# A change to a kernel

A Trainium2 kernel in raw Bass. Each change is traced through the code before it is run; then its result is given, and at the end why.

## The inputs

The reference program's inputs, by name, type and shape:

~~~text
x: float32 [64, 128, 256]
ctx_1024: float32 [64, 128, 256]
g_xattn: float32 [2]
g_ffn: float32 [2]
L0_xattn_W_qkv: float32 [256, 768]
L0_xattn_W_proj: float32 [256, 256]
L0_xattn_b_proj: float32 [256]
L0_ffn_router_w: float32 [8, 256]
L0_ffn_w1: float32 [8, 256, 1024]
L0_ffn_b1: float32 [8, 1024]
L0_ffn_w2: float32 [8, 1024, 256]
L0_ffn_b2: float32 [8, 256]
L1_xattn_wq: float32 [256, 256]
L1_xattn_wk: float32 [256, 256]
L1_xattn_wv: float32 [256, 256]
L1_xattn_wo: float32 [256, 256]
L1_ffn_gate_W: float32 [256, 4]
L1_ffn_gate_b: float32 [4]
L1_ffn_W1: float32 [4, 256, 256]
L1_ffn_b1: float32 [4, 256]
L1_ffn_g1: float32 [4, 256]
L1_ffn_be1: float32 [4, 256]
L1_ffn_W2: float32 [4, 256, 256]
L1_ffn_b2: float32 [4, 256]
L1_ffn_g2: float32 [4, 256]
L1_ffn_be2: float32 [4, 256]
~~~

## The kernel

This version passes the check below. Parts that the changes do not touch are left out, as marked.

~~~python
from contextlib import ExitStack
import concourse.bass as bass
from concourse import mybir
P = 128
ALU = mybir.AluOpType
ACT = mybir.ActivationFunctionType
AX_X = mybir.AxisListType.X
F32 = mybir.dt.float32
F32R = mybir.dt.float32r
BF16 = mybir.dt.bfloat16
I32 = mybir.dt.int32
U32 = mybir.dt.uint32
LN_EPS = 1e-5
class At:
    def __init__(self, pair, off, span=2):
        if isinstance(pair, int):
            pair, off = 0, span * pair + off
        self.pair, self.off, self.span = pair, off, span
    def __add__(self, n):
        return At(self.pair, self.off + n, self.span)
    def __sub__(self, n):
        return At(self.pair, self.off - n, self.span)
    @property
    def known(self):
        return isinstance(self.pair, int)
    @property
    def begun(self):
        return not self.known or self.off >= 0
    @property
    def at_edge(self):
        return self.known and self.off >= 0
    @property
    def parity(self):
        return self.off % 2
    def times(self, n, plus=0):
        return self.pair * (self.span * n) + (self.off * n + plus)
    def ring(self, count, n, plus=0):
        assert self.known or self.span % count == 0
        return self.pair * (self.span // count * n) + ((self.off // count) * n + plus)
    def within(self, count):
        return not self.known or 0 <= self.off < count
class Signal:
    def __init__(self, sem, per=1, base=0):
        self.sem, self.per, self.base = sem, per, base
    def after(self, batches):
        return Signal(self.sem, self.per, self.base + batches * self.per)
    def of(self, b):
        return self.sem
    def at(self, b, nth=None):
        return b.times(self.per, self.base + (self.per if nth is None else nth))
# ... lines 51 to 55 left out
    def of(self, b):
        return self.sems[b.off % len(self.sems)]
    def at(self, b):
        return b.ring(len(self.sems), 16 * self.per, self.base + 16 * self.per)
def run_steps(eng, count, lead, tail, warm, step, span=2, start=None):
# ... lines 61 to 65 left out
    last = (count - lead) // span * span
    for s in range(-lead if start is None else start, first):
        step(At(0, s, span))
    with eng.Fori(first // span, last // span) as turn:
        for n in range(span):
            step(At(turn, n, span))
    for s in range(last, count + tail):
        step(At(0, s, span))
def flamingo_gated(nc, x, ctx_in, consts, gates, wq, wk, wv, wp, b_proj, router, w1_0, b1_0, w2_0, b2_0,
                   gate_w, gate_w_first, w1_1, w1_first_1, b2_1, g1_1, be1_1, w2_1, g2_1, be2_1, out):
    B, S, D = x.shape
    C = D // P
    H = 16
    DH = D // H
# ... lines 80 to 89 left out
    E1 = w1_1.shape[2]
    SOFT = float(DH) ** -0.5
# ... lines 92 to 101 stand in the diff
    F_AFTER = 67
    FIRST_WEIGHTS, FIRST_SPLIT, SPLIT_PARTS = 1, 5, 8
    assert E0 * CAP // P % ZERO_PARTS == 0
    es = ExitStack()
    with es:
        def sb(name, shape, dt=F32):
            return es.enter_context(nc.sbuf_tensor(name, shape, dt))
# ... lines 109 to 114 left out
        x1_d = nc.dram_tensor("x1_d", (B, S, D), F32, kind="Internal").ap()
# ... lines 116 to 119 left out
        ps = es.enter_context(nc.psum_tensor("ps", [P, 8, 512], F32))
        scores = ps[:, 0:4, :]
        b4, b5, b6, b7 = (ps[:, n, :] for n in (4, 5, 6, 7))
        cst = sb("cst", [P, consts.shape[1]])
# ... lines 124 to 134 left out
        at = 288
# ... lines 136 to 138 left out
        ones_r = sb("ones_r", [P, P], F32R)
        tri = sb("tri", [P, P], BF16)
        ones_bf = sb("ones_bf", [P, P], BF16)
        g_in = sb("g_in", [P, 4])
        g_t = sb("g_t", [P, 4])
# ... lines 144 to 150 stand in the diff
        onehot = sb("onehot", [P, CH + 1, E0], BF16)
        slot_all = sb("slot_all", [P, B], I32)
        wgt_all = sb("wgt_all", [P, B])
        w_q = sb("w_q", [P, C, D])
        w_k = sb("w_k", [P, C, D])
        wk_lo = sb("wk_lo", [P, C, D], F32R)
        wk_hi = sb("wk_hi", [P, C, D], F32R)
        w_vp = sb("w_vp", [P, C, D])
        wv_hi = sb("wv_hi", [P, C, D], F32R)
        wv_lo = sb("wv_lo", [P, C, D], F32R)
        wp_hi = sb("wp_hi", [P, C, D], F32R)
        wp_lo = sb("wp_lo", [P, C, D], F32R)
        bp_g = sb("bp_g", [P, D])
        w_r = sb("w_r", [P, C, E0])
# ... lines 165 to 171 stand in the diff
        y_in = psb("y_in", [P, 4, D])
        slot_in = psb("slot_in", [P, 4, 1], I32)
        rows8 = psb("rows8", [P, 8, D])
        x2 = xh2 = rows8
        st1 = psb("st1", [P, 6])
        mv1 = psb("mv1", [P, 2])
        rs1 = psb("rs1", [P, 2])
        xh = psb("xh", [P, D])
        x_t = psb("x_t", [P, C, P])
        x2_t = psb("x2_t", [P, C, P])
        q_in = psb("q_in", [P, 4, 2, P])
        k_in = psb("k_in", [P, 2, 2, 2, P])
        q_r = psb("q_r", [P, 2, 2, P], F32R)
        qm = psb("qm", [P, 2, 2, 2, P])
        km_r = psb("km_r", [P, 2, 2, 2, P], F32R)
        prob_t = psb("prob_t", [P, H, P])
        o_pad = psb("o_pad", [P, 4, P])
        rden = psb("rden", [P, H])
        o_n = psb("o_n", [P, H, DH])
# ... lines 191 to 193 left out
        x1 = psb("x1", [P, 4, D])
# ... lines 195 to 321 left out
        attention = signals(
            "", {},
            dict(slot_read=1, x2_done=1, n1_stats=2, n1_rstd=2, xh_done=1, x_turned=1, x_t_done=1, q_done=1, q_out=2, k_done=1, k_out=1, c_hi_done=1, c_lo_done=1,
                 km_done=1, qm_done=1, v_done=1, v_out=1, s1_done=1, max_done=1, max_turned=1, nmax_done=1, s2_done=1, exp_done=1,
                 av_done=1, o_pad_done=1, o1_done=1, o_norm=2, o2_done=1, o_t_done=2, o_lo_done=1, pr_done=1, res_biased=1, x1_done=1,
# ... lines 327 to 366 left out
        def row(t, b):
            if b.known:
                return t[b.off]
            return t[bass.ds(b.times(1), 1)].rearrange("a p n -> p (a n)")
        block = es.enter_context(nc.Block())
        @block.sync
        def _(sp):
# ... lines 374 to 397 left out
            def layer1_weights():
                sp.wait_ge(s_padded, 3)
                for dst, src in ((w1f, w1_1), (w2f, w2_1), (gw_in, gate_w), (gw_first, gate_w_first), (w1_first, w1_first_1), (b2_raw, b2_1), (g1_in, g1_1),
                                 (be1_in, be1_1), (g2_in, g2_1), (be2_in, be2_1)):
                    sp.dma_start(dst[0:E1] if dst is be2_in else dst[:], src).then_inc(s_fw, 16)
            def attention_weights(n):
                for dst, src in ((w_q, wq), (w_k, wk), (w_vp, wv)):
                    sp.dma_start(dst[:], src[n]).then_inc(s_w[n], 16)
            def fstep(s):
                b = s + 4
                if b.within(B):
                    if (b - 8).begun:
                        sp.wait_ge(f["summed"].of(b - 8), f["summed"].at(b - 8))
                    if s.known and s.off < B + TAIL[1] - F_AFTER:
                        sp.wait_ge(y1["x1_stored"].of(b), y1["x1_stored"].at(b))
                    sp.dma_start(x3[:, b.off % 8, :], row(x3_d, b)).then_inc(f["x3_came"].of(b), 16)
                b = s - 4
                if b.within(B):
                    sp.wait_ge(f["mix"].of(b), f["mix"].at(b))
                    sp.dma_start(row(out, b), x4[:, b.parity, :]).then_inc(f["x4_stored"].of(b), 16)
            for n in range(2):
# ... lines 419 to 421 left out
                if n == 0:
                    sp.dma_start(bp_g[:], b_proj).then_inc(s_bp, 16)
                x_src = x if n == 0 else x1_d
                dst_d = x1_d if n == 0 else x3_d
                def step(s):
                    if n == 0 and s.known and s.off == FIRST_WEIGHTS:
# ... lines 428 to 439 stand in the diff
                            sp.wait_ge(y["c_lo_done"].of(e - 3), y["c_lo_done"].at(e - 3))
                        for t in range(2):
                            b = e + t
                            sp.dma_start(c_t[:, e.off // 2 % 2, :, t, :], row(ctx_in, b).rearrange("p (c k) -> p c k", c=C))\
                                .then_inc(y["c_came"].of(b), 16)
                    b = s - 5
                    if b.within(B):
                        sp.wait_ge(y["x1_done"].of(b), y["x1_done"].at(b))
                        sp.dma_start(row(dst_d, b), x1[:, b.off % 4, :]).then_inc(y["x1_stored"].of(b), 16)
# ... lines 449 to 457 left out
                    if n == 1 and s.known and s.off >= F_AFTER - 4:
                        fstep(At(0, s.off - F_AFTER))
# ... lines 460 to 463 left out
                for b in range(B - 4, B):
                    sp.wait_ge(y["x1_stored"].of(At(0, b)), y["x1_stored"].at(At(0, b)))
                if n == 0:
                    for b in range(B - 8, B):
                        sp.wait_ge(sy[0]["scattered"].of(At(0, b)), sy[0]["scattered"].at(At(0, b)))
# ... lines 469 to 497 left out
        def _(pool):
# ... lines 499 to 505 left out
            def fstep(s):
# ... lines 507 to 539 left out
                if b.within(B):
# ... lines 541 to 543 left out
                    nc.gpsimd.tensor_tensor(u2s[:], u2g[:, b.parity, 0:2, :], u2g[:, b.parity, 2:4, :], ALU.add).then_inc(f["halved"].sem, 1)
                b = s - 2
                if b.within(B):
                    pool.wait_ge(f["halved"].of(b), f["halved"].at(b))
                    nc.gpsimd.tensor_tensor(u2t[:], u2s[:, 0, :], u2s[:, 1, :], ALU.add).then_inc(f["summed"].sem, 1)
                    pool.wait_ge(f["summed"].of(b), f["summed"].at(b, 1))
                    nc.gpsimd.tensor_tensor(rest[:, b.parity, :], u2t[:], x3[:, b.off % 8, :], ALU.add).then_inc(f["summed"].sem, 1)
                b = s - 3
                if b.within(B):
# ... lines 553 to 556 left out
                    nc.gpsimd.tensor_tensor(x4[:, b.parity, :], rest[:, b.parity, :], mixed[:, b.parity, :], ALU.add).then_inc(f["mix"].sem, 1)
            for n in range(2):
                y = sy[n]
                def masked(dst, src):
                    return nc.gpsimd.tensor_tensor(dst, src.unsqueeze(2).to_broadcast([P, 2, 2, P]),
                                                   head_mask.unsqueeze(1).unsqueeze(3).to_broadcast([P, 2, 2, P]), ALU.mult)
                def rstd(stats, mv, rs, steps, b):
                    pool.wait_ge(stats.of(b), stats.at(b))
                    if (b - 1).begun:
                        pool.wait_ge(steps.of(b - 1), steps.at(b - 1))
                    nc.gpsimd.tensor_tensor(rs[:, 0:1], mv[:, 1:2], eps, ALU.add).then_inc(steps.sem, 1)
# ... lines 568 to 574 stand in the diff
                        rstd(y["n1_stats"], mv1, rs1, y["n1_rstd"], b)
                    b = s - 5
                    if n == 0 and b.within(B):
# ... lines 578 to 584 stand in the diff
                        nc.gpsimd.tensor_copy(slot_in[:, b.off % 4, :], token(slot_all, b)).then_inc(y["slot_read"].sem, 1)
                        pool.wait_ge(y["slot_read"].of(b), y["slot_read"].at(b))
# ... lines 587 to 592 left out
                    b = s - 1
                    if n == 0 and b.within(B):
# ... lines 595 to 601 stand in the diff
                        pool.wait_ge(y["o_t_done"].of(b), y["o_t_done"].at(b))
                        if (b - 2).begun:
                            pool.wait_ge(y["pr_done"].of(b - 2), y["pr_done"].at(b - 2))
                        nc.gpsimd.tensor_tensor(o_lo[:, b.parity], o_t[:, b.parity], o_hi[:, b.parity], ALU.subtract)\
                            .then_inc(y["o_lo_done"].sem, 1)
                    b = s
                    if b.within(B):
                        if (b - 2).begun:
                            pool.wait_ge(y["s1_done"].of(b - 2), y["s1_done"].at(b - 2))
                        pool.wait_ge(y["k_out"].of(b), y["k_out"].at(b))
                        masked(km_r[:, b.parity], k_in[:, b.off // 2 % 2, :, b.off % 2, :]).then_inc(y["km_done"].sem, 1)
                        if (b - 2).begun:
                            pool.wait_ge(y["s2_done"].of(b - 2), y["s2_done"].at(b - 2))
                        pool.wait_ge(y["q_out"].of(b), y["q_out"].at(b, 1))
                        masked(qm[:, b.parity], q_in[:, b.off % 4]).then_inc(y["qm_done"].sem, 1)
                    e = s + 2
                    if e.off % 2 == 0 and e.within(B):
                        r = e.off // 2 % 3
                        pool.wait_ge(y["c_hi_done"].of(e + 1), y["c_hi_done"].at(e + 1))
                        nc.gpsimd.tensor_tensor(c_lo[:, r], c_t[:, e.off // 2 % 2], c_hi[:, r], ALU.subtract)\
                            .then_inc(y["c_lo_done"].sem, 2)
# ... lines 623 to 644 left out
        def _(act):
# ... lines 646 to 650 left out
            def fstep(s):
# ... lines 652 to 683 left out
                if b.within(B):
# ... lines 685 to 687 left out
                    nc.scalar.activation(gw8_t[0:E1, b.parity, :], ps[0:E1, 1, 0:P], ACT.Copy).then_inc(f["gw_t_done"].sem, 1)
# ... lines 689 to 699 left out
            for n in range(2):
                y = sy[n]
                act.wait_ge(s_w[n], 48)
# ... lines 703 to 723 stand in the diff
                            act.wait_ge(y["q_done"].of(b - 1), y["q_done"].at(b - 1))
                        nc.scalar.activation(x_t[:].rearrange("p a k -> p (a k)"), b7[:, P:P + D], ACT.Copy)\
                            .then_inc(y["x_t_done"].sem, 1)
                    b = s - 4
                    if b.within(B):
# ... lines 729 to 733 left out
                        nc.scalar.activation(o_t[:, b.parity].rearrange("p a k -> p (a k)"), b4[:, 0:D], ACT.Copy).then_inc(y["o_t_done"].sem, 1)
                        nc.scalar.activation(o_hi[:, b.parity].rearrange("p a k -> p (a k)"), b4[:, 0:D], ACT.Copy).then_inc(y["o_t_done"].sem, 1)
                    b = s - 3
                    if b.within(B):
                        act.wait_ge(y["av_done"].of(b), y["av_done"].at(b))
# ... lines 739 to 744 stand in the diff
                        act.wait_ge(y["c_came"].of(e), y["c_came"].at(e))
                        act.wait_ge(y["c_came"].of(e + 1), y["c_came"].at(e + 1))
                        if (e - 5).begun:
                            act.wait_ge(y["v_done"].of(e - 5), y["v_done"].at(e - 5))
                        nc.scalar.activation(c_hi[:, r].rearrange("p c t k -> p (c t k)"),
                                             c_t[:, e.off // 2 % 2].rearrange("p c t k -> p (c t k)"), ACT.Copy).then_inc(y["c_hi_done"].sem, 2)
                    b = s - 6
                    if n == 0 and b.within(B):
                        act.wait_ge(y["x2_turned"].of(b), y["x2_turned"].at(b))
# ... lines 754 to 769 stand in the diff
                        if (b - 1).begun:
                            act.wait_ge(y["av_done"].of(b - 1), y["av_done"].at(b - 1))
                        nc.scalar.activation(prob_t[:].rearrange("p a k -> p (a k)"), scores.rearrange("p a k -> p (a k)"),
# ... lines 773 to 781 left out
                    if n == 0 and s.known and FIRST_SPLIT <= s.off < FIRST_SPLIT + SPLIT_PARTS:
                        k = s.off - FIRST_SPLIT
                        cols = slice(k * 4096 // SPLIT_PARTS, (k + 1) * 4096 // SPLIT_PARTS)
                        act.wait_ge(z["w_came"].of(At(0, 0)), z["w_came"].at(At(0, 0)))
                        nc.scalar.activation(w_hl[:, 0, 0, cols], w_raw0[:, cols], ACT.Copy)\
                            .then_inc(s_first_hi if k < SPLIT_PARTS - 1 else z["wh_done"].sem, 1 if k < SPLIT_PARTS - 1 else PARTS)
                    if n == 1 and s.off == LAST_SPLIT:
                        act.wait_ge(s_fw, 16 * 10)
                        nc.scalar.activation(be2_in[0:E1], be2_in[0:E1], ACT.Copy, scale=g_t[0:E1, 3:4]).then_inc(s_fset, 1)
                    if n == 1 and s.off == LAST_SPLIT + 12:
                        act.wait_ge(s_fset2, 8)
                        nc.scalar.activation(w1_hi[:, 0], w1f[:, 0], ACT.Copy).then_inc(s_fset, 1)
                    if n == 1 and s.off == LAST_SPLIT + 13:
                        act.wait_ge(s_fset2, 9)
                        nc.scalar.activation(w1_hi[:, 1], w1f[:, 1], ACT.Copy).then_inc(s_fset, 1)
                        nc.scalar.activation(gw_hl[:, :, 0, :], gw_in[:], ACT.Copy).then_inc(s_fset, 1)
# ... lines 798 to 851 left out
        def _(pe):
# ... lines 853 to 855 left out
            def fstep(s):
# ... lines 857 to 865 left out
                if b.within(B):
# ... lines 867 to 869 left out
                    for half in range(2):
                        dst = ps[:, 2 + half, :]
                        two = slice(2 * half, 2 * half + 2)
# ... lines 873 to 938 left out
            for n in range(2):
# ... lines 940 to 955 left out
                    mm.then_inc(y["s2_done"].sem, 1)
                def max_scores(b):
# ... lines 958 to 970 left out
                    mm.then_inc(y["s1_done"].sem, 1)
                def step(s):
# ... lines 973 to 983 left out
                    if b.within(B):
                        p = b.parity
                        pe.wait_ge(y["v_out"].of(b), y["v_out"].at(b))
                        pe.wait_ge(y["exp_done"].of(b), y["exp_done"].at(b))
                        if (b - 2).begun:
                            pe.wait_ge(y["x1_done"].of(b - 2), y["x1_done"].at(b - 2))
                        elif (b - 1).begun:
                            pe.wait_ge(y["o_pad_done"].of(b - 1), y["o_pad_done"].at(b - 1))
# ... lines 992 to 998 stand in the diff
                    if n == 0 and b.within(B):
                        pe.wait_ge(y["xh2_done"].of(b), y["xh2_done"].at(b))
                        if (b + 2).within(B):
                            pe.wait_ge(y["o_t_done"].of(b + 2), y["o_t_done"].at(b + 2))
# ... lines 1003 to 1025 stand in the diff
                    b = s - 2
                    if b.within(B):
                        pe.wait_ge(y["nmax_done"].of(b), y["nmax_done"].at(b))
                        scores_turned(b)
                    b = s - 3
                    if b.within(B):
# ... lines 1032 to 1034 left out
                        elif (b - 1).begun:
# ... lines 1036 to 1039 left out
                    if n == 0:
                        counts = (s - 10).off % CH == 0 and (s - 10).within(B)
                        routes = (s - 6).within(B)
                        if (counts or routes) and not (s - 3).within(B):
                            if (s - 5).within(B):
                                pe.wait_ge(y["x1_done"].of(s - 5), y["x1_done"].at(s - 5))
                            else:
                                pe.wait_ge(y["lg_read"].of(s - 7), y["lg_read"].at(s - 7))
                        if counts:
                            c = chunk(s - 10)
                            pe.wait_ge(y["top_steps"].of(c), y["top_steps"].at(c))
                            pe.matmul(b6[:, 272:272 + 5 * E0], tri[:], onehot[:].rearrange("p t e -> p (t e)"),
                                      start=True, stop=False, skip_group_check=True)
                            for j in range(CH):
                                mm = pe.matmul(b6[:, 272 + (j + 1) * E0:272 + 5 * E0], ones_bf[:],
# ... lines 1055 to 1057 left out
                        if routes:
                            b = s - 6
                            pe.wait_ge(y["x2_t_done"].of(b), y["x2_t_done"].at(b))
                            for c in range(C):
# ... lines 1062 to 1070 stand in the diff
                            mm = pe.transpose(b7[:, (1 + c) * P:(2 + c) * P], xh[:, c * P:(c + 1) * P], ident)
                        mm.then_inc(y["x_turned"].sem, 1)
                    b = s - 4
                    if b.within(B):
                        pe.wait_ge(y["o_lo_done"].of(b), y["o_lo_done"].at(b))
                        if not (b + 1).within(B):
                            pe.wait_ge(y["x1_done"].of(b - 1), y["x1_done"].at(b - 1))
                        if b.known and b.off == 0:
                            pe.wait_ge(s_wp[n], 3)
                        for c in range(C):
                            for ot, w in ((o_hi, wp_hi), (o_hi, wp_lo), (o_lo, wp_hi)):
# ... lines 1082 to 1110 stand in the diff
                        pe.wait_ge(y["exp_done"].of(At(0, B - 1)), y["exp_done"].at(At(0, B - 1)))
                    if n == 1 and s.known and s.off >= F_AFTER - 4:
                        fstep(At(0, s.off - F_AFTER))
                run_steps(pe, B, LEAD, TAIL[n], WARM, step, None)
                if n == 0:
# ... lines 1116 to 1124 left out
                    turn(At(0, 0))
                    for n_g in range(NH):
                        g = At(0, n_g)
# ... lines 1128 to 1160 left out
        def _(dve):
# ... lines 1162 to 1184 left out
            def out_of_psum(b, half):
                if (b - 2).begun:
                    dve.wait_ge(f["halved"].of(b - 2), f["halved"].at(b - 2))
                two = slice(2 * half, 2 * half + 2)
                nc.vector.tensor_tensor(u2g[:, b.parity, two, :].rearrange("p e n -> p (e n)"), ps[:, 6 + half, :],
                                        g2_in[:, two, :].rearrange("p e n -> p (e n)"), ALU.mult).then_inc(f["u_done"].sem, 1)
            def fstep(s):
# ... lines 1192 to 1249 left out
                if b.within(B):
# ... lines 1251 to 1253 left out
                    nc.vector.bn_stats(fst[:], x3[:, b.off % 8, :]).then_inc(f["st"].sem, 1)
# ... lines 1255 to 1259 left out
                    nc.vector.tensor_scalar(fmv[:, 1:2], fmv[:, 1:2], eps, None, ALU.add).then_inc(f["st"].sem, 1)
                    nc.vector.tensor_scalar(fmv[:, 0:1], fmv[:, 0:1], -1.0, None, ALU.mult).then_inc(f["st"].sem, 1)
# ... lines 1262 to 1268 left out
            for n in range(2):
                y = sy[n]
                dve.wait_ge(s_wv[n], 2)
                nc.vector.tensor_tensor(wv_lo[:], w_vp[:], wv_hi[:], ALU.subtract).then_inc(s_wv[n], 1)
                nc.vector.tensor_tensor(wk_lo[:], w_k[:], wk_hi[:], ALU.subtract).then_inc(s_wv[n], 1)
                def step(s):
                    b = s - 1
                    if b.within(B):
                        if (b - 2).begun:
                            dve.wait_ge(y["max_turned"].of(b - 2), y["max_turned"].at(b - 2))
# ... lines 1279 to 1291 stand in the diff
                        dve.wait_ge(y["n2_rstd"].of(b), y["n2_rstd"].at(b))
                        if (b - 8).begun:
                            dve.wait_ge(y["scattered"].of(b - 8), y["scattered"].at(b - 8))
                        nc.vector.tensor_scalar(xh2[:, b.off % 8, :], x1[:, b.off % 4, :], mv2[:, 0:1], rs2[:, 1:2], ALU.subtract, ALU.mult)\
                            .then_inc(y["xh2_done"].sem, 1)
                    b = s - 1
                    if b.within(B):
                        dve.wait_ge(y["max_turned"].of(b), y["max_turned"].at(b))
                        if (b - 2).begun:
                            dve.wait_ge(y["s2_done"].of(b - 2), y["s2_done"].at(b - 2))
                        nc.vector.tensor_tensor(nmax_x[:, b.parity], b7[:, 0:P].unsqueeze(1).to_broadcast([P, 4, P]),
                                                row_mask.unsqueeze(2).to_broadcast([P, 4, P]), ALU.mult).then_inc(y["nmax_done"].sem, 1)
                    b = s - 12
                    if n == 0 and b.off % CH == 0 and b.within(B):
# ... lines 1306 to 1309 left out
                        nc.vector.tensor_scalar(posc[:], pos[:], float(CAP), -1.0, ALU.min, ALU.add).then_inc(st.sem, 1)
# ... lines 1311 to 1313 left out
                        nc.vector.tensor_scalar(far[:], kept[:], -FAR, FAR, ALU.mult, ALU.add).then_inc(st.sem, 1)
                        nc.vector.tensor_tensor(slot_f[:], ecap[:], posc[:], ALU.add).then_inc(st.sem, 1)
                        dve.wait_ge(st.of(c), st.at(c, 7))
                        nc.vector.scalar_tensor_tensor(out=token(wgt_all, b, CH), in0=p8[:], scalar=g_t[:, 2:3], in1=kept[:],
                                                       op0=ALU.mult, op1=ALU.mult).then_inc(st.sem, 1)
                        dve.wait_ge(st.of(c), st.at(c, 9))
                        nc.vector.tensor_copy(token(slot_all, b, CH), slot_f[:]).then_inc(st.sem, 1)
                        nc.vector.tensor_tensor(slot_s[:, c.parity, :], slot_f[:], far[:], ALU.add).then_inc(st.sem, 1)
                        dve.wait_ge(st.of(c), st.at(c, 12))
                    b = s - 11
                    if n == 0 and b.off % CH == 0 and b.within(B):
# ... lines 1325 to 1327 left out
                        nc.vector.tensor_tensor(cumsel[:], cum[:], onehot[:, 0:CH, :], ALU.mult).then_inc(st.sem, 1)
                        dve.wait_ge(st.of(c), st.at(c, 1))
                        nc.vector.tensor_reduce(pos[:], cumsel[:], AX_X, ALU.add).then_inc(st.sem, 1)
# ... lines 1331 to 1344 stand in the diff
                        nc.vector.bn_aggr(mv1[:], st1[:]).then_inc(y["n1_stats"].sem, 1)
                    b = s - 3
                    if b.within(B):
# ... lines 1348 to 1351 left out
                        nc.vector.reciprocal(rden[:].unsqueeze(2), o_q[:, :, DH:DH + 1]).then_inc(y["o_norm"].sem, 1)
                        dve.wait_ge(y["o_norm"].of(b), y["o_norm"].at(b, 1))
                        nc.vector.tensor_tensor(o_n[:], o_q[:, :, 0:DH], rden[:].unsqueeze(2).to_broadcast([P, H, DH]), ALU.mult)\
# ... lines 1355 to 1358 left out
                    if n == 0 and b.off % CH == 0 and b.within(B):
# ... lines 1360 to 1363 left out
                        nc.vector.tensor_tensor(cum[:], b6[:, 272:272 + CH * E0].rearrange("p (t e) -> p t e", e=E0),
                                                base[:].unsqueeze(1).to_broadcast([P, CH, E0]), ALU.add).then_inc(y["cum_read"].sem, 1)
                        dve.wait_ge(y["cum_read"].of(c), y["cum_read"].at(c, 1))
                        nc.vector.tensor_tensor(base[:], b6[:, 272 + CH * E0:272 + 5 * E0], base[:], ALU.add).then_inc(y["cum_read"].sem, 1)
                    b = s - 6
                    if n == 0 and b.within(B):
                        dve.wait_ge(y["lg_done"].of(b), y["lg_done"].at(b))
                        nc.vector.tensor_copy(lg[:, b.off % CH, :], b6[:, 256:256 + E0]).then_inc(y["lg_read"].sem, 1)
                    b = s - 4
                    if b.within(B):
                        dve.wait_ge(y["pr_done"].of(b), y["pr_done"].at(b))
                        if n == 0:
# ... lines 1376 to 1389 stand in the diff
                        nc.vector.bn_stats(st2[:], x1[:, b.off % 4, :]).then_inc(y["n2_stats"].sem, 1)
                        dve.wait_ge(y["n2_stats"].of(b), y["n2_stats"].at(b, 1))
# ... lines 1392 to 1395 left out
                    if n == 0 and b.off % CH == 0 and b.within(B):
# ... lines 1397 to 1403 left out
                        nc.vector.tensor_tensor(diff[:], lg[:], top[:].unsqueeze(2).to_broadcast([P, CH, E0]), ALU.subtract).then_inc(st.sem, 1)
                        dve.wait_ge(st.of(c), st.at(c, 2))
                        nc.vector.scalar_tensor_tensor(out=firsts[:], in0=diff[:], scalar=0.0,
                                                       in1=rev_e.unsqueeze(1).to_broadcast([P, CH, E0]),
                                                       op0=ALU.is_ge, op1=ALU.mult).then_inc(st.sem, 1)
# ... lines 1409 to 1591 left out
    B = i["x"].shape[0]
# ... lines 1593 to 1643 left out
~~~

## The check

Each version is built for the chip and then run in the instruction-level simulator with its race detector on. The run must end, and the outputs must be finite and agree with the reference within bounds. A version can fail by a data race, a semaphore race, a deadlock, NaN or inf, wrong values, a read of memory that it has not written, or a refusal by the build. The simulator fills memory that was never written with NaN and refuses most reads of bytes that still belong to an earlier tile.

## Change 1, to the kernel above

~~~diff
--- before.py
+++ after.py
@@ -92,10 +92,10 @@
     HP = 4
     FAR = float(1 << 20)
     assert S == P and C == 2 and DH == 16 and CAP % G == 0 and B % 8 == 0
-    LEAD, TAIL, WARM, SPAN = 4, (13, 6), 16, 8
+    LEAD, TAIL, WARM, SPAN = 5, (13, 6), 16, 8
     CH = 4
-    ATTENTION_WORDS = 20480
-    QK_AT, PROB_AT = 9998, 14606
+    ATTENTION_WORDS = 21504
+    QK_AT, PROB_AT = 11022, 15630
     PARTS = 4
     ZERO_PARTS = 12
     LAST_WEIGHTS, LAST_SPLIT = 2, 7
@@ -144,7 +144,7 @@
         zeros = sb("zeros", [P, D])
         pool_tick = sb("pool_tick", [1, 1])
         dve_tick = sb("dve_tick", [1, 1])
-        v_aug = sb("v_aug", [P, 2, H, 32])
+        v_aug = sb("v_aug", [P, 4, H, 32])
         nmax = sb("nmax", [P, 2, 4, 32])
         nmax_x = sb("nmax_x", [P, 2, 4, P], F32R)
         base = sb("base", [P, E0])
@@ -165,7 +165,7 @@
         phase = es.enter_context(ExitStack())
         def psb(name, shape, dt=F32):
             return phase.enter_context(nc.sbuf_tensor(name, shape, dt))
-        x_in = psb("x_in", [P, 8, D])
+        x_in = psb("x_in", [P, 12, D])
         c_t = psb("c_t", [P, 2, C, 2, P])
         c_lo = psb("c_lo", [P, 3, C, 2, P], F32R)
         c_hi = psb("c_hi", [P, 3, C, 2, P], F32R)
@@ -428,12 +428,12 @@
                         weights(At(0, 0))
                     if n == 1 and s.known and s.off == LAST_WEIGHTS:
                         layer1_weights()
-                    b = s + 3
+                    b = s + 4
                     if b.within(B):
                         free = y["x1_done"] if n == 0 else y["x2_done"]
-                        if (b - 8).begun:
-                            sp.wait_ge(free.of(b - 8), free.at(b - 8))
-                        sp.dma_start(x_in[:, b.off % 8, :], row(x_src, b)).then_inc(y["x_came"].of(b), 16)
+                        if (b - 12).begun:
+                            sp.wait_ge(free.of(b - 12), free.at(b - 12))
+                        sp.dma_start(x_in[:, b.off % 12, :], row(x_src, b)).then_inc(y["x_came"].of(b), 16)
                     e = s + 3
                     if e.off % 2 == 0 and e.within(B):
                         if (e - 3).begun:
@@ -568,7 +568,7 @@
                     pool.wait_ge(steps.of(b), steps.at(b, 1))
                     nc.gpsimd.tensor_tensor(rs[:, 1:2], rs[:, 0:1], neg_half, ALU.pow).then_inc(steps.sem, 1)
                 def step(s):
-                    b = s + 1
+                    b = s + 2
                     if b.within(B):
                         if (b - 1).begun:
                             pool.wait_ge(y["xh_done"].of(b - 1), y["xh_done"].at(b - 1))
@@ -578,7 +578,7 @@
                         if (b - 1).begun:
                             pool.wait_ge(y["xh2_done"].of(b - 1), y["xh2_done"].at(b - 1))
                         rstd(y["n2_stats"], mv2, rs2, y["n2_rstd"], b)
-                    b = s + 4
+                    b = s + 5
                     if n == 1 and b.within(B):
                         if (b - 4).begun:
                             pool.wait_ge(y["x2_done"].of(b - 4), y["x2_done"].at(b - 4))
@@ -595,7 +595,7 @@
                         pool.wait_ge(y["xh_done"].of(b), y["xh_done"].at(b))
                         if b.known and b.off == 0:
                             pool.wait_ge(s_bias, 1)
-                        nc.gpsimd.tensor_tensor(x_in[:, b.off % 8, :], x_in[:, b.off % 8, :], bp_g[:], ALU.add)\
+                        nc.gpsimd.tensor_tensor(x_in[:, b.off % 12, :], x_in[:, b.off % 12, :], bp_g[:], ALU.add)\
                             .then_inc(y["res_biased"].sem, 1)
                     b = s - 4
                     if b.within(B):
@@ -703,21 +703,17 @@
                 nc.scalar.activation(wk_hi[:], w_k[:], ACT.Copy).then_inc(s_wv[n], 1)
                 nc.scalar.activation(wv_hi[:], w_vp[:], ACT.Copy).then_inc(s_wv[n], 1)
                 def step(s):
-                    e = s
-                    if e.off % 2 == 0 and e.within(B):
-                        act.wait_ge(y["k_done"].of(e + 1), y["k_done"].at(e + 1))
-                        if (e - 3).begun:
-                            act.wait_ge(y["s2_done"].of(e - 3), y["s2_done"].at(e - 3))
-                            act.wait_ge(y["km_done"].of(e - 3), y["km_done"].at(e - 3))
-                        nc.scalar.activation(k_in[:, e.off // 2 % 2].rearrange("p m t k -> p (m t k)"), b5, ACT.Copy).then_inc(y["k_out"].sem, 2)
-                    e = s - 3
-                    if e.off % 2 == 0 and e.within(B):
-                        act.wait_ge(y["v_done"].of(e + 1), y["v_done"].at(e + 1))
-                        if (e - 1).begun:
-                            act.wait_ge(y["av_done"].of(e - 1), y["av_done"].at(e - 1))
-                        nc.scalar.activation(v_aug[:, :, :, 0:DH], b5.rearrange("p (t h d) -> p t h d", t=2, h=H),
-                                             ACT.Copy).then_inc(y["v_out"].sem, 2)
                     b = s
+                    if b.within(B):
+                        act.wait_ge(y["q_done"].of(b), y["q_done"].at(b))
+                        if (b - 4).begun:
+                            act.wait_ge(y["qm_done"].of(b - 4), y["qm_done"].at(b - 4))
+                        nc.scalar.activation(q_in[:, b.off % 4].rearrange("p a k -> p (a k)"), b5[:, 0:2 * P], ACT.Copy).then_inc(y["q_out"].sem, 1)
+                        if (b - 2).begun:
+                            act.wait_ge(y["s1_done"].of(b - 2), y["s1_done"].at(b - 2))
+                        nc.scalar.activation(q_r[:, b.parity].rearrange("p a k -> p (a k)"), b5[:, 0:2 * P], ACT.Copy)\
+                            .then_inc(y["q_out"].sem, 1)
+                    b = s + 1
                     if b.within(B):
                         act.wait_ge(y["x_turned"].of(b), y["x_turned"].at(b))
                         if (b - 1).begun:
@@ -739,6 +735,21 @@
                         if (b - 1).begun:
                             act.wait_ge(y["o1_done"].of(b - 1), y["o1_done"].at(b - 1))
                         nc.scalar.activation(o_pad[:].rearrange("p a k -> p (a k)"), b6, ACT.Copy).then_inc(y["o_pad_done"].sem, 1)
+                    e = s
+                    if e.off % 2 == 0 and e.within(B):
+                        act.wait_ge(y["k_done"].of(e + 1), y["k_done"].at(e + 1))
+                        if (e - 3).begun:
+                            act.wait_ge(y["s2_done"].of(e - 3), y["s2_done"].at(e - 3))
+                            act.wait_ge(y["km_done"].of(e - 3), y["km_done"].at(e - 3))
+                        nc.scalar.activation(k_in[:, e.off // 2 % 2].rearrange("p m t k -> p (m t k)"), b5, ACT.Copy).then_inc(y["k_out"].sem, 2)
+                    e = s - 1
+                    if e.off % 2 == 0 and e.within(B):
+                        act.wait_ge(y["v_done"].of(e + 1), y["v_done"].at(e + 1))
+                        if (e - 3).begun:
+                            act.wait_ge(y["av_done"].of(e - 3), y["av_done"].at(e - 3))
+                        two = slice(2 * (e.off // 2 % 2), 2 * (e.off // 2 % 2) + 2)
+                        nc.scalar.activation(v_aug[:, two, :, 0:DH], b5.rearrange("p (t h d) -> p t h d", t=2, h=H),
+                                             ACT.Copy).then_inc(y["v_out"].sem, 2)
                     e = s + 2
                     if e.off % 2 == 0 and e.within(B):
                         r = e.off // 2 % 3
@@ -754,16 +765,6 @@
                         if (b - 1).begun:
                             act.wait_ge(y["lg_done"].of(b - 1), y["lg_done"].at(b - 1))
                         nc.scalar.activation(x2_t[:].rearrange("p a k -> p (a k)"), b4[:, 0:D], ACT.Copy).then_inc(y["x2_t_done"].sem, 1)
-                    b = s
-                    if b.within(B):
-                        act.wait_ge(y["q_done"].of(b), y["q_done"].at(b))
-                        if (b - 4).begun:
-                            act.wait_ge(y["qm_done"].of(b - 4), y["qm_done"].at(b - 4))
-                        nc.scalar.activation(q_in[:, b.off % 4].rearrange("p a k -> p (a k)"), b5[:, 0:2 * P], ACT.Copy).then_inc(y["q_out"].sem, 1)
-                        if (b - 2).begun:
-                            act.wait_ge(y["s1_done"].of(b - 2), y["s1_done"].at(b - 2))
-                        nc.scalar.activation(q_r[:, b.parity].rearrange("p a k -> p (a k)"), b5[:, 0:2 * P], ACT.Copy)\
-                            .then_inc(y["q_out"].sem, 1)
                     b = s - 2
                     if b.within(B):
                         act.wait_ge(y["s2_done"].of(b), y["s2_done"].at(b))
@@ -992,7 +993,7 @@
                         for r in range(H):
                             j, g = r // 4, r % 4
                             h = 8 * (g // 2) + 2 * j + g % 2
-                            mm = pe.matmul(b6[32 * g:32 * g + 32, j * P:(j + 1) * P], v_aug[:, p, h, :], prob_t[:, r, :],
+                            mm = pe.matmul(b6[32 * g:32 * g + 32, j * P:(j + 1) * P], v_aug[:, b.off % 4, h, :], prob_t[:, r, :],
                                            start=True, stop=True, tile_position=(0, 32 * g))
                         mm.then_inc(y["av_done"].sem, 1)
                     b = s - 6
@@ -1003,23 +1004,33 @@
                         for c in range(C):
                             mm = pe.transpose(b4[:, c * P:(c + 1) * P], xh2[:, b.off % 8, c * P:(c + 1) * P], ident)
                         mm.then_inc(y["x2_turned"].sem, 1)
-                    b = s
-                    if b.within(B):
-                        pe.wait_ge(y["x_t_done"].of(b), y["x_t_done"].at(b))
-                        if b.off % 2 == 0:
-                            pe.wait_ge(y["k_out"].of(b + 1), y["k_out"].at(b + 1))
-                        elif (b - 2).begun:
-                            pe.wait_ge(y["v_out"].of(b - 2), y["v_out"].at(b - 2))
-                        else:
-                            pe.wait_ge(y["q_out"].of(b - 1), y["q_out"].at(b - 1))
+                    if s.within(B):
+                        pe.wait_ge(y["q_out"].of(s), y["q_out"].at(s))
+                    e = s
+                    if e.off % 2 == 0 and e.within(B):
+                        r = e.off // 2 % 3
+                        pe.wait_ge(y["c_lo_done"].of(e + 1), y["c_lo_done"].at(e + 1))
                         for m in range(C):
                             for c in range(C):
-                                mm = pe.matmul(b5[:, m * P:(m + 1) * P], w_q[:, c, m * P:(m + 1) * P], x_t[:, c, :],
-                                               start=(c == 0), stop=(c == C - 1))
-                        mm.then_inc(y["q_done"].sem, 1)
+                                for w, ct in ((wk_hi, c_hi), (wk_hi, c_lo), (wk_lo, c_hi)):
+                                    mm = pe.matmul(b5[:, m * 2 * P:(m + 1) * 2 * P], w[:, c, m * P:(m + 1) * P],
+                                                   ct[:, r, c].rearrange("p t k -> p (t k)"),
+                                                   start=(c == 0 and w is wk_hi and ct is c_hi), stop=(c == C - 1 and w is wk_lo))
+                            mm.then_inc(y["k_done"].sem, 1)
+                    e = s - 1
+                    if e.off % 2 == 0 and e.within(B):
+                        r = e.off // 2 % 3
+                        for t in range(2):
+                            for c in range(C):
+                                for ct, w in ((c_hi, wv_hi), (c_hi, wv_lo), (c_lo, wv_hi)):
+                                    mm = pe.matmul(b5[:, t * D:(t + 1) * D], ct[:, r, c, t, :], w[:, c, :],
+                                                   start=(c == 0 and ct is c_hi and w is wv_hi), stop=(c == C - 1 and ct is c_lo))
+                            mm.then_inc(y["v_done"].sem, 1)
                     b = s - 1
                     if b.within(B):
                         pe.wait_ge(y["max_done"].of(b), y["max_done"].at(b))
+                        if (b + 2).within(B):
+                            pe.wait_ge(y["x_t_done"].of(b + 2), y["x_t_done"].at(b + 2))
                         if not (b + 1).within(B):
                             pe.wait_ge(y["nmax_done"].of(b - 1), y["nmax_done"].at(b - 1))
                         pe.transpose(b7[:, 0:P], nmax[:, b.parity].rearrange("p j r -> p (j r)"), ident).then_inc(y["max_turned"].sem, 1)
@@ -1062,9 +1073,11 @@
                                 mm = pe.matmul(b6[:, 256:256 + E0], x2_t[:, c, :], w_r[:, c, :],
                                                start=(c == 0), stop=(c == C - 1))
                             mm.then_inc(y["lg_done"].sem, 1)
-                    b = s + 1
+                    b = s + 2
                     if b.within(B):
                         pe.wait_ge(y["xh_done"].of(b), y["xh_done"].at(b))
+                        if (b - 1).begun:
+                            pe.wait_ge(y["x_t_done"].of(b - 1), y["x_t_done"].at(b - 1))
                         if (b - 2).begun:
                             pe.wait_ge(y["nmax_done"].of(b - 2), y["nmax_done"].at(b - 2))
                         for c in range(C):
@@ -1082,29 +1095,18 @@
                                 mm = pe.matmul(b6[:, 0:D], ot[:, b.parity, c, :], w[:, c, :],
                                                start=(c == 0 and ot is o_hi and w is wp_hi), stop=(c == C - 1 and ot is o_lo))
                         mm.then_inc(y["pr_done"].sem, 1)
-                    if s.off >= 0 and (s.off % 2 == 0 or (s + 1).within(B)):
-                        last = s if s.within(B) else At(0, B - 1)
-                        pe.wait_ge(y["q_out"].of(last), y["q_out"].at(last))
-                    e = s + 1
-                    if e.off % 2 == 0 and e.within(B):
-                        r = e.off // 2 % 3
-                        pe.wait_ge(y["c_lo_done"].of(e + 1), y["c_lo_done"].at(e + 1))
+                    b = s + 1
+                    if b.within(B):
+                        pe.wait_ge(y["x_t_done"].of(b), y["x_t_done"].at(b))
+                        if s.off >= 0 and s.off % 2 == 0:
+                            pe.wait_ge(y["k_out"].of(s + 1), y["k_out"].at(s + 1))
+                        elif s.off > 0:
+                            pe.wait_ge(y["v_out"].of(s), y["v_out"].at(s))
                         for m in range(C):
                             for c in range(C):
-                                for w, ct in ((wk_hi, c_hi), (wk_hi, c_lo), (wk_lo, c_hi)):
-                                    mm = pe.matmul(b5[:, m * 2 * P:(m + 1) * 2 * P], w[:, c, m * P:(m + 1) * P],
-                                                   ct[:, r, c].rearrange("p t k -> p (t k)"),
-                                                   start=(c == 0 and w is wk_hi and ct is c_hi), stop=(c == C - 1 and w is wk_lo))
-                            mm.then_inc(y["k_done"].sem, 1)
-                    e = s - 2
-                    if e.off % 2 == 0 and e.within(B):
-                        r = e.off // 2 % 3
-                        for t in range(2):
-                            for c in range(C):
-                                for ct, w in ((c_hi, wv_hi), (c_hi, wv_lo), (c_lo, wv_hi)):
-                                    mm = pe.matmul(b5[:, t * D:(t + 1) * D], ct[:, r, c, t, :], w[:, c, :],
-                                                   start=(c == 0 and ct is c_hi and w is wv_hi), stop=(c == C - 1 and ct is c_lo))
-                            mm.then_inc(y["v_done"].sem, 1)
+                                mm = pe.matmul(b5[:, m * P:(m + 1) * P], w_q[:, c, m * P:(m + 1) * P], x_t[:, c, :],
+                                               start=(c == 0), stop=(c == C - 1))
+                        mm.then_inc(y["q_done"].sem, 1)
                     if n == 1 and s.known and s.off == F_AFTER - 1:
                         pe.wait_ge(s_fset, 5)
                         pe.wait_ge(s_fset2, 27)
@@ -1279,13 +1281,13 @@
                         dve.wait_ge(y["s1_done"].of(b), y["s1_done"].at(b))
                         nc.vector.tensor_reduce(nmax[:, b.parity, :, 0:4], scores.rearrange("p a (r k) -> p a r k", k=P),
                                                 AX_X, ALU.max, negate=True).then_inc(y["max_done"].sem, 1)
-                    b = s + 1
+                    b = s + 2
                     if b.within(B):
                         dve.wait_ge(y["n1_rstd"].of(b), y["n1_rstd"].at(b))
                         if (b - 1).begun:
                             dve.wait_ge(y["x_turned"].of(b - 1), y["x_turned"].at(b - 1))
-                        src = x_in if n == 0 else x2
-                        nc.vector.tensor_scalar(xh[:], src[:, b.off % 8, :], mv1[:, 0:1], rs1[:, 1:2], ALU.subtract, ALU.mult)\
+                        src = x_in[:, b.off % 12, :] if n == 0 else x2[:, b.off % 8, :]
+                        nc.vector.tensor_scalar(xh[:], src, mv1[:, 0:1], rs1[:, 1:2], ALU.subtract, ALU.mult)\
                             .then_inc(y["xh_done"].sem, 1)
                     b = s - 5
                     if n == 0 and b.within(B):
@@ -1331,14 +1333,14 @@
                         nc.vector.tensor_scalar(ecap[:], first[:], -float(CAP), float(E0 * CAP), ALU.mult, ALU.add).then_inc(st.sem, 1)
                         dve.wait_ge(y["ex_done"].of(c), y["ex_done"].at(c))
                         nc.vector.tensor_reduce(den8[:], ex8[:], AX_X, ALU.add).then_inc(st.sem, 1)
-                    b = s + 2
+                    b = s + 3
                     if b.within(B):
                         dve.wait_ge(y["x_came"].of(b), y["x_came"].at(b))
-                        src = x_in
+                        src = x_in[:, b.off % 12, :]
                         if n == 1:
-                            src = x2
+                            src = x2[:, b.off % 8, :]
                             dve.wait_ge(y["x2_done"].of(b), y["x2_done"].at(b))
-                        nc.vector.bn_stats(st1[:], src[:, b.off % 8, :]).then_inc(y["n1_stats"].sem, 1)
+                        nc.vector.bn_stats(st1[:], src).then_inc(y["n1_stats"].sem, 1)
                         dve.wait_ge(y["n1_stats"].of(b), y["n1_stats"].at(b, 1))
                         if not b.known:
                             carrier()
@@ -1376,14 +1378,14 @@
                             dve.wait_ge(y["res_biased"].of(b), y["res_biased"].at(b))
                         if (b - 4).begun:
                             dve.wait_ge(y["x1_stored"].of(b - 4), y["x1_stored"].at(b - 4))
-                        res = x_in if n == 0 else x2
-                        nc.vector.tensor_tensor(x1[:, b.off % 4, :], b6[:, 0:D], res[:, b.off % 8, :], ALU.add).then_inc(y["x1_done"].sem, 1)
-                    b = s + 3
+                        res = x_in[:, b.off % 12, :] if n == 0 else x2[:, b.off % 8, :]
+                        nc.vector.tensor_tensor(x1[:, b.off % 4, :], b6[:, 0:D], res, ALU.add).then_inc(y["x1_done"].sem, 1)
+                    b = s + 4
                     if n == 1 and b.within(B):
                         dve.wait_ge(y["x_came"].of(b), y["x_came"].at(b))
                         dve.wait_ge(y["y_came"].of(b), y["y_came"].at(b))
                         nc.vector.scalar_tensor_tensor(out=x2[:, b.off % 8, :], in0=y_in[:, b.off % 4, :], scalar=token(wgt_all, b),
-                                                       in1=x_in[:, b.off % 8, :], op0=ALU.mult, op1=ALU.add).then_inc(y["x2_done"].sem, 1)
+                                                       in1=x_in[:, b.off % 12, :], op0=ALU.mult, op1=ALU.add).then_inc(y["x2_done"].sem, 1)
                     b = s - 4
                     if n == 0 and b.within(B):
                         dve.wait_ge(y["x1_done"].of(b), y["x1_done"].at(b))
~~~

### Trace

1. Hunks in order.
 - LEAD goes 4 to 5. ATTENTION_WORDS, QK_AT and PROB_AT each grow by 1024 words.
 - `v_aug` goes from 2 to 4 slots, `x_in` from 8 to 12.
 - Sync: the `x_in` load moves to `s + 4`, slot `% 12`, and waits on b-12.
 - Pool: the rstd block moves to `s + 2` and the n == 1 block to `s + 5`; the bias add uses `% 12`.
 - ACT: the q copies move to the front, x_t moves to `s + 1`, k_out moves after o_pad, and v_out moves to `e = s - 1` with `two`.
 - PE: av reads `v_aug[:, b.off % 4]`. K and V products move up (e = s, e = s-1). Max transpose gains an x_t_done wait. The xh transposes move to `s + 2` with a new x_t_done(b-1) wait. The q product moves to the end for `s + 1`.
 - DVE: xh moves to `s + 2`, bn_stats to `s + 3`, x2 to `s + 4`; `x_in` slots become `% 12`.

2. Space. `x_in` adds 4 × 256 × 4 = 4096 bytes per partition, which is 1024 words and equals the growth of the three constants. `v_aug` adds 2 × 16 × 32 × 4 = 4096 bytes. The total cannot be formed, because many buffers are left out.

3. Slots of `v_aug`. Writer: `two = slice(2 * (e.off // 2 % 2), ...)`; e=0 takes slots 0-1, e=2 takes 2-3, e=4 takes 0-1 again. Reader: `b.off % 4`, so b=0..3 read 0..3. The reuse at e=4 waits `av_done` of e-3 = 1, and slots 0-1 are last read by av(1). The ring agrees. The constant columns 16..31 of the new slots must be set by the initialiser, which is left out.

4. Bank b5 on PE and ACT. At even s, PE waits q_out(s), writes K, and the q product for s+1 waits `k_out` of s+1. At odd s, PE waits q_out(s), writes V, and the next q waits `v_out` of s. ACT copies q, then k or v, in the matching order. For s=0: q(0) is produced at s=-1, ACT copies it at s=0, K(0,1) follows, ACT copies k, and q(1) is written. Each overwrite has a completed read in front of it.

5. Bank b7. The x transposes write `b7[:, (1 + c) * P:...]`, the max transpose writes `b7[:, 0:P]`, ACT reads x_turned data and DVE reads the max. The max transpose of s-1 waits x_t_done of b+2 = s+1, so ACT has left the bank. The x transposes for b = s+2 wait x_t_done of b-1 = s+1. Does the remaining wait still fit? The unchanged lines under the moved `b = s + 2` are `if (b - 2).begun:` and `pe.wait_ge(y["nmax_done"].of(b - 2), y["nmax_done"].at(b - 2))`. With b = s+2 this asks for nmax_done of batch s; with the old `b = s + 1` it asked for batch s-1.

6. Who increments nmax_done? The DVE block at `b = s - 1`: `dve.wait_ge(y["max_turned"].of(b), y["max_turned"].at(b))`, then the multiply into `nmax_x` with `.then_inc(y["nmax_done"].sem, 1)`. Batch s is thus done in DVE step s+1, after max_turned(s). Who increments max_turned? PE, at `b = s - 1`: `pe.transpose(b7[:, 0:P], nmax...)...then_inc(y["max_turned"].sem, 1)`. Batch s is thus turned in PE step s+1. PE in step s waits for something that needs PE in step s+1.

7. First trips by hand, PE.
 - s=-2: b=0; b-1 and b-2 are negative, so no wait on them; x_turned(0) is issued.
 - s=-1: b=1; (b-1)=0 begun, waits x_t_done(0). ACT at s=-1 copies x_t(0), since its block is now `b = s + 1`; this is reachable. (b-2)=-1 is not begun. Then q(0) is produced.
 - s=0: q_out(0) comes from ACT step 0; K is issued; the max block has b=-1 and does nothing. Transposes: b=2, waits xh_done(2) from DVE step 0, waits x_t_done(1) from ACT step 0. Then (b-2)=0 is begun, because `self.off >= 0` holds for 0.
 - The value: nmax_done has per=1, and `at` gives 0·1 + 0 + 1 = 1 for batch 0 (a fresh base).
 - So PE waits at s=0 for nmax_done ≥ 1.

8. Can that 1 arrive? DVE reaches its nmax block for b=0 in step 1 and waits max_turned(0) ≥ 1. PE would issue that transpose in step 1, behind the blocked wait. PE's instruction stream is in program order; the reorder the Trainium skill describes for TensorE only pulls weight loads ahead of matmuls, not a transpose past a semaphore wait. No other printed line increments nmax_done or max_turned. The cycle PE → DVE → PE is closed. In the previous version PE at s=1 asked for nmax_done(0) after having issued max_turned(0) in that same step, so the wait was satisfiable; the one-step shift made it circular.

9. Is there an escape through layout or base? `begun` skips the wait only for negative offsets, and At(0, 0) is not negative. LEAD=5 only starts the steps at s=-5. Steps up to s=0 are known steps ahead of any loop, provided the omitted `first` is not negative; inside a loop `begun` is true as well, so the wait would still be emitted.

10. The remaining place: `x_in` slots `% 12` against `SPAN` 8. If an engine that touches `x_in` runs its Fori with span 8, batch 8t+8 has offset 8 when loaded and offset 0 at `b = s - 4`, hence slots 8 and 0. The run_steps calls of sync, pool and DVE are left out, so which span they pass is not settled. Any damage would start only after the warm steps, long after s=0.

11. Other waits checked. Pool's rstd for s+2 waits n1_stats(s+2), from DVE step s-1, and xh_done(s+1), from DVE step s-1. DVE's xh(s+2) waits x_turned(s+1), from PE step s-1. These are satisfiable.

12. Weighing. The circular wait of PE at s=0 on nmax_done(0) holds on every schedule and is met in the first steps. The slot ring of `x_in` is possible but later and partly unseen, and the space total is unseen. The forecast is a hang: PE, then DVE, and then the engines behind them stop for ever.

Verdict before the run: it deadlocks (chance of passing: 3 in 100).

### Result

The version deadlocked.

~~~text
DeadlockException: Deadlock detected!
simulate(): machine quiescent with 13 timeline(s) still parked — deadlock:
  Core 0: PE waits for DVE, DVE waits for PE.
  The program has branches, so an instruction said to be still to come may never run.
  Core 0: PE is stuck at I-13819 (Matmult, kernel.py:1084): nmax_done (Sem135) is 0 and must be >= 1. DVE I-32331 (TensorTensor, kernel.py:1304) would add 1, but comes 3 instructions after I-32326, where DVE is stuck; 127 more instructions would add to it.
  Core 0: DVE is stuck at I-32326 (TensorReduce, kernel.py:1282): s1_done (Sem132) is 0 and must be >= 1. PE I-13836 (Matmult, kernel.py:969) would add 1, but comes 15 instructions after I-13819, where PE is stuck; 127 more instructions would add to it.
  Core 0: SP is stuck at I-96 (DMACopy, kernel.py:443): c_lo_done (Sem127) is 4 and must be >= 6. PL I-3323 (TensorTensor, kernel.p
~~~

## Trying a fix

Steps 5 to 8 found it: PE at line 1084 wants nmax_done ≥ 1; DVE, parked on s1_done, cannot supply it. The wait needs `b - 3`. The max transpose of batch B-2, once covered by the x transposes' wait, also needs its own nmax_done wait.

~~~diff
--- before.py
+++ after.py
@@ -1032,5 +1032,5 @@
                         if (b + 2).within(B):
                             pe.wait_ge(y["x_t_done"].of(b + 2), y["x_t_done"].at(b + 2))
-                        if not (b + 1).within(B):
+                        if not (b + 2).within(B):
                             pe.wait_ge(y["nmax_done"].of(b - 1), y["nmax_done"].at(b - 1))
                         pe.transpose(b7[:, 0:P], nmax[:, b.parity].rearrange("p j r -> p (j r)"), ident).then_inc(y["max_turned"].sem, 1)
@@ -1079,6 +1079,6 @@
                         if (b - 1).begun:
                             pe.wait_ge(y["x_t_done"].of(b - 1), y["x_t_done"].at(b - 1))
-                        if (b - 2).begun:
-                            pe.wait_ge(y["nmax_done"].of(b - 2), y["nmax_done"].at(b - 2))
+                        if (b - 3).begun:
+                            pe.wait_ge(y["nmax_done"].of(b - 3), y["nmax_done"].at(b - 3))
                         for c in range(C):
                             mm = pe.transpose(b7[:, (1 + c) * P:(2 + c) * P], xh[:, c * P:(c + 1) * P], ident)
~~~

At step s PE now waits for nmax_done of s-1, whose max transpose it has already issued; this keeps DVE's read of b7 ahead of the x transposes. The added tail wait asks for batch B-3, turned one step earlier. The space was accepted by the build. Left open are the `x_in` slots `% 12` if an unseen engine loop uses span 8, and the initialiser of the new `v_aug` slots. A pass is likelier than not. Chance of passing: 70 in 100.

The patched version failed with a data race.

~~~text
RaceCondition: Single-core race (core 0)
WRITE(rows8) without proper synchronization with prior op READ(rows8) which is DVE instruction #1927, but this WRITE is only synchronized with DVE instructions through #1925.
Prior Instruction I-36916 : DVE TensorTensor wait:S[pr_done]>=65 out=[dt.float32@x1_set:[[1024, 128], [1, 256]]] in=[dt.float32@ps_set+3072:[[4096, 128], [1, 256]], dt.float32@rows8_set:[[2048, 128], [1, 256]]] op=AluOpType.add  update:S[x1_done]++1
[cut]
~~~

### A second try, on top of the first

The first fault is gone: layer 0 ran through, and a fault that the deadlock hid now shows. The prior READ of `rows8`, DVE #1927, is the `x1` add; pr_done ≥ 65 makes it batch 0 of layer 1, at s=4. The WRITE is cut off, but in that step `b = s + 4` has DVE write `x2[:, b.off % 8, :]` for batch 8, which is slot 0 again. With the old `s + 3` that write came a step later; now it follows the read in the same step, and its waits cover DVE only through #1925. Issue order on DVE is not enough for the check, so the write has to be ordered after that read, and a wait for x1_done of b-8 does it. A wait there keeps the new lead and takes no space. The `x_in` and `v_aug` rings already have such waits.

~~~diff
--- before.py
+++ after.py
@@ -1385,4 +1385,6 @@
                         dve.wait_ge(y["x_came"].of(b), y["x_came"].at(b))
                         dve.wait_ge(y["y_came"].of(b), y["y_came"].at(b))
+                        if (b - 8).begun:
+                            dve.wait_ge(y["x1_done"].of(b - 8), y["x1_done"].at(b - 8))
                         nc.vector.scalar_tensor_tensor(out=x2[:, b.off % 8, :], in0=y_in[:, b.off % 4, :], scalar=token(wgt_all, b),
                                                        in1=x_in[:, b.off % 12, :], op0=ALU.mult, op1=ALU.add).then_inc(y["x2_done"].sem, 1)
~~~

The `x1` add of b-8 is issued just before the `x2` block in the same DVE step and increments x1_done itself, so the wait can always be met and orders the write after #1927. Earlier readers of the slot lie before that add in the DVE stream. Layer 0 passing its steps speaks for the `x_in` slots. What remains is a later fault in the tail of layer 1 or the feed-forward steps behind it, which makes a pass likely but not certain. Chance of passing: 82 in 100.

The patched version passed the check.

The pass confirms both waits: `b - 3` cures the deadlock, the x1_done wait the race. The second wait holds DVE's x2 write until the x1 add has finished. More `rows8` slots would be another way, for space, which no run tried. "also needs its own nmax_done wait" is wrong: PE waits for max_done of B-2, which DVE issues after nmax of B-3. The patched version was not run on a chip.

## Why change 1 failed

By the code, an engine must not wait for a value whose producer needs that engine's own later instruction. Before the change `b = s + 1` made `b - 2` mean s-1, already turned in that step. A chip would hang too (not run): the Trainium skill's TensorE page lets only weight loads pass in-flight matmuls. By the race run, the check asks that a compute write to a reused ring slot be ordered after the slot's last reader by a wait or an explicit drain, even on one engine. That wait need not name the reader: with `s + 3` the `x2` block had no wait on x1_done, and that version passed.

The trace in hindsight. The trace's forecast was right. Steps 5 to 7 decided it: batch s asked for at s=0, value 1, recounted and correct.

Step 8 is false in one place: "DVE reaches its nmax block for b=0 in step 1 and waits max_turned(0) ≥ 1". DVE stops earlier, at the TensorReduce waiting for s1_done. The max_turned cycle that the step names is real in the code but is not the one met.

Step 9 leaned on the omitted `first`, and its proviso is too weak: `range(..., first)` leaves `first` out, so `first` must be positive, not merely non-negative, for s=0 to stand ahead of the loop. The message confirms that the wait was emitted and reached.

The `v_aug` initialiser, the space total and the `% 12` ring against the span rested on left-out lines. The run that deadlocked shows that the build accepted the space; it does not settle the other two. The patched version keeps all three and passed the check, so step 10's possible second fault did not show there.

The trace did not check the ring of 8 of `x2`: with `b = s + 4` DVE overwrites the slot of batch s-4, which its residual add reads just before in the same step. The first try's run showed that this fails the check as a data race; that try's forecast had not named it either. Whether a chip would give wrong values there is not shown.

To carry over. When a block in a software-pipelined step moves to an earlier step, recompute each wait's batch offset in it, and check that its producer's chain needs nothing this engine issues later in program order. Then recheck each ring that the block writes: for the check, a wait or an explicit drain must order a compute write after the slot's last reader, directly or through other waits, even on the same engine.
